# A change to a kernel

A Trainium2 kernel in raw Bass. Each change is traced through the code before it is run; then its result is given, and at the end why.

## The inputs

From the reference program:

~~~python
kernel_name = 'mk_vit_tower_cls_d1_tok_img256_r4_f965d7'
~~~

The reference program's inputs, by name, type and shape:

~~~text
x: float32 [32, 64, 64, 3]
cls_tok: float32 [1, 1, 64]
L0_tok_fc0_w: float32 [3, 32]
L0_tok_fc0_b: float32 [32]
L0_tok_sw0: float32 [32, 32, 20, 20]
L0_tok_cw0: float32 [32, 32]
L0_tok_cb0: float32 [32]
L0_tok_sw1: float32 [32, 32, 20, 20]
L0_tok_cw1: float32 [32, 32]
L0_tok_cb1: float32 [32]
L0_tok_sw2: float32 [32, 32, 20, 20]
L0_tok_cw2: float32 [32, 32]
L0_tok_cb2: float32 [32]
L0_tok_sw3: float32 [32, 32, 20, 20]
L0_tok_cw3: float32 [32, 32]
L0_tok_cb3: float32 [32]
L0_tok_fc1_w: float32 [32, 64]
L0_tok_fc1_b: float32 [64]
L0_tok_fc2_w: float32 [64, 1]
L0_tok_fc2_b: float32 [1]
L0_attn_w_qkv: float32 [64, 192]
L0_attn_b_qkv: float32 [192]
L0_attn_w_proj: float32 [64, 64]
L0_attn_b_proj: float32 [64]
L0_ffn_gate_w: float32 [64, 64]
L0_ffn_lattice_weights: float32 [64, 64, 64]
L0_ffn_out_w: float32 [64, 64]
L0_ffn_out_b: float32 [64]
L0_ffn_ln_g: float32 [64]
L0_ffn_ln_b: float32 [64]
~~~

## The kernel

This version passes the check below. Parts that the changes do not touch are left out, as marked.

~~~python
from contextlib import ExitStack
import concourse.bass as bass
from concourse import mybir
NIMG, GRID, CH, MODES, LAYERS = 32, 64, 32, 20, 4
FC = 64
RI = 2
B4 = 4
NG = 4
GIMG = B4 * NG
PASSES = NIMG // GIMG
PIX = GRID * GRID
BANK = 512
# ... lines 13 to 19 left out
ROUNDS = GIMG // 2
SPW = KYG * KOUT
N_MIX = (MIXB + 3) // 4
SETS = 2
RING = 5
SLOT = [0, 1, 2, 3, 4]
LAST = MODES - B4
FB = 4
EXPAND_AT = 4
BIAS = CH
DH0 = CH + 1
EH0 = DH0 + KOUT
TABLE = EH0 + 4 * Q
TOK = GRID + 1
HEADS, HD = 8, 8
EXPERTS, TOPK = 64, 6
RADIUS = 32
EH = EXPERTS // 2
EPS = 1e-5
NT = NIMG * TOK
BC = 4
NC = NIMG // BC
CT = BC * TOK
NZ = 5
ZT = NT // NZ
VH = HD + 1
LW = EXPERTS + 2
SENTINEL = -3.0e38
# ... lines 48 to 62 stand in the diff
    return 6 + (i - ROWS_AT - 22) // 2 if i in (ROWS_AT + 22, ROWS_AT + 24) else None
SELECTED = EXPERTS // 16
LAG = 3
TAIL_LOADS = 13
CONST_LOADS = 8
F32, BF16 = mybir.dt.float32, mybir.dt.bfloat16
ALU = mybir.AluOpType
ACT = mybir.ActivationFunctionType
AX = mybir.AxisListType
class Count:
    def __init__(self, sem, per_turn, unit=1, credit=0):
        self.sem, self.stride, self.unit, self.credit = sem, per_turn * unit, unit, credit
class Steps:
    def __init__(self, eng):
        self.eng, self.turn = eng, 0
    def wait(self, count, done):
        value = self.turn * count.stride + done * count.unit + count.credit
        if value > 0:
            self.eng.wait_ge(count.sem, value)
    def next(self):
        self.turn += 1
def vit_kernel(nc, coords_w, coords_c, expand0, fc0_t, tables, spec_w, fc1_w, fc1_b, fc2_w, fc2_b,
               w_qkv, b_qk, b_v, w_proj, b_proj, gate_w, w_expert, out_w, out_b, ln_g, ln_b, cls_rows,
               head_mask, outside, band4, dft_w, idft_w, ident_in,
               spec_scr, hid_scr, out):
    ctx = ExitStack()
    with ctx:
        def sb(name, shape, dt=F32):
            return ctx.enter_context(nc.sbuf_tensor(name, shape, dt))
        def sem(name):
            return ctx.enter_context(nc.semaphore(name))
        X = sb("X", [128, NG, B4, 4, 4, GRID])
        XC = sb("XC", [128, GIMG, 2, GRID])
# ... lines 96 to 125 left out
        GATE, WO, OB = sb("GATE", [GRID, EXPERTS]), sb("WO", [128, GRID]), sb("OB", [TOK, GRID])
        LNG, LNB = sb("LNG", [TOK, GRID]), sb("LNB", [TOK, GRID])
# ... lines 128 to 157 left out
        H = arena[0:TOK, 0:2048].rearrange("p (b d) -> p b d", b=NIMG)
        Y = arena[0:TOK, 2048:6144].rearrange("p (b t d) -> p b t d", b=NIMG, t=2)
# ... lines 160 to 177 left out
        LG = arena[0:TOK, 14272:14272 + NIMG * LW].rearrange("p (b e) -> p b e", b=NIMG)
        LR = MIXED[0:TOK, 640:640 + NIMG * LW].rearrange("p (b e) -> p b e", b=NIMG)
        SC = XC[0:TOK].rearrange("p b c w -> p (b c w)").rearrange("p (b e) -> p b e", b=NIMG)
        SC3 = [m.rearrange("p (b g t e) -> p b g t e", b=LB, g=2, t=3)
               for m in (arena[0:TOK, 10272:10272 + LB * 6 * EH], arena[0:TOK, 12352:12352 + LB * 6 * EH])]
        F = SC
        ZX = modes_mem[:, NT:NT + ZR * ZT].rearrange("p (r t) -> p r t", r=ZR)
        LT = modes_mem[:, 0:NT]
        PARTS3 = sw_mem[:, 0:NT].bitcast(BF16).rearrange("p (g t) -> p g t", g=2)
        REST = sw_mem[:, 6 * HT + 1024:6 * HT + 1024 + 2 * NT].rearrange("p (g t) -> p g t", g=2)
        WE = spec_mem[:, 0:EXPERTS // 2 * GRID].rearrange("p (e d) -> p e d", d=GRID)
        SEL = sw_mem[:, 6 * HT:6 * HT + 1024].bitcast(BF16).rearrange("p (e n) -> p e n", n=128)
        SQ = T1[0:TOK].rearrange("p s a b -> p (s a b)")[:, 0:NIMG * GRID].rearrange("p (b d) -> p b d", b=NIMG)
        M8 = spec_mem[0:TOK, 2560:2560 + NIMG * 8].rearrange("p (b e) -> p b e", b=NIMG)
        smx = sb("smx", [TOK, NIMG, HEADS])
        emx = sb("emx", [TOK, NIMG, HEADS])
        rden = sb("rden", [TOK, NIMG, HEADS])
        st = sb("st", [TOK, 4, NIMG])
        h_in, last_h_in, tail_w = sem("tokens_loaded"), sem("last_tokens_loaded"), sem("tail_weights_loaded")
        middle_h_in, wide_zeroed = sem("middle_tokens_loaded"), sem("qkv_rows_zeroed")
        hidden_tokens = hid_scr.rearrange("p g b (h w) -> h (p g b) w", w=GRID)
        keys_zeroed, probs_zeroed = sem("lower_keys_zeroed"), sem("lower_probabilities_zeroed")
        we_in, sel_ready, zeros_set = sem("expert_weights_loaded"), sem("selector_ready"), sem("part_zeros_set")
        nv_full, nv_ready, em_ready, nw_ready = sem("outside_full"), sem("outside_ready"), sem("exp_max_ready"), sem("outside_weighed")
        ones_set = sem("ones_set")
        high_ready, rest_ready, mid_ready, lo_ready = sem("high_ready"), sem("rest_ready"), sem("middle_ready"), sem("low_ready")
        dve_step = sem("dve_step")
        var_ready, dev_ready = sem("variance_ready"), sem("deviation_ready")
        centred, squared, y_ready = sem("centred"), sem("squared"), sem("layernorm_ready")
# ... lines 207 to 212 stand in the diff
        k_full, k_ready = sem("k_full"), sem("k_ready")
        v_full, v_ready = sem("v_full"), sem("v_ready")
        km_ready, s_full, s_ready = sem("masked_keys_ready"), sem("scores_full"), sem("scores_ready")
        max_ready, sub_ready, exp_ready = sem("max_ready"), sem("shifted_ready"), sem("exp_ready")
        pt_full, pt_ready = sem("pt_full"), sem("pt_ready")
        o_full, o_ready = sem("o_full"), sem("o_ready")
        ot_full, ot_ready = sem("ot_full"), sem("ot_ready")
        pj_full, pj_ready = sem("projected_full"), sem("projected_ready")
        lg_full, lg_ready = sem("logits_full"), sem("logits_ready")
        le_ready, lx_ready, sc_ready = sem("shifted_logits_ready"), sem("exp_logits_ready"), sem("expert_scores_ready")
        st_full = sem("st_full")
        gt_full, gt_ready = sem("gate_rows_full"), sem("gate_rows_ready")
        bc_full, zx_ready, zx_used = sem("broadcast_full"), sem("zx_ready"), sem("zx_used")
        lt_full, lt_ready = sem("lt_full"), sem("lt_ready")
        f_full, f_ready = sem("ffn_full"), sem("ffn_ready")
        out_ready, last_ready, out_stored = sem("out_ready"), sem("last_chunk_ready"), sem("out_stored")
        SPR = [PSALL[:, 2 * i:2 * i + 2, 0:4 * TOK] for i in range(2)]
        PTP = PSALL[:, 4:6, 0:4 * TOK]
        def straight(eng, d, x):
            at = 64 * x + RI * B4 * d
            eng.dma_start(MODE[0][at:at + RI * B4].rearrange("p y k o -> p y (k o)"),
                          MIXED[NG * x:128:2 * NG, d * MODES * CH:(d + 1) * MODES * CH]
                          ).then_inc(straight_in.sem, 16)
        def tail_sync(sp):
            sp.dma_start(H[1:TOK, NIMG - B4:], hidden_tokens[:, NIMG - B4:]).then_inc(last_h_in, 16)
            sp.dma_start(WE, w_expert).then_inc(we_in, 16)
            for k in range(LK):
                a = slice(k * LB, (k + 1) * LB)
                if k < LK - 1:
# ... lines 242 to 245 left out
            sp.wait_ge(out_stored, 16 * LK)
        def tail_tensor(pe):
# ... lines 248 to 277 left out
            for c in range(NC + 2):
                if c < NC:
# ... lines 280 to 282 left out
                    transposes(c, lambda b: Y[:, b, 0, :], GRID, PS[c % 2], yt_full)
                if 1 <= c <= NC:
# ... lines 285 to 287 left out
            def scores(b):
                if b == 0:
                    pe.wait_ge(q_ready, NC)
                    pe.wait_ge(k_ready, NC)
                    pe.wait_ge(v_ready, NC)
                    pe.wait_ge(yt_ready, NC)
                    pe.wait_ge(nv_ready, NC)
# ... lines 295 to 335 left out
            def gate_rows(c):
# ... lines 337 to 342 left out
                if c % 2 == 0:
                    pe.wait_ge(y_ready, LK + c * BC // LB + 1)
                if c:
                    pe.wait_ge(lg_ready, c)
                transposes(c, lambda b: Y[:, b].rearrange("p t d -> p (t d)"), 128, PS[7] if c < 2 else PS[0], gt_full)
            def gate_logits(c):
                pe.wait_ge(gt_ready, c + 1)
                for i in range(BC):
                    b = c * BC + i
                    m = pe.matmul((PS[7] if c < 2 else PS[1])[0:TOK, i * EXPERTS:(i + 1) * EXPERTS], YT[0:GRID, b * TOK:(b + 1) * TOK],
                                  GATE[:], start=True, stop=True)
                m.then_inc(lg_full, 1)
            def score_rows(c):
                if c == 0:
                    pe.wait_ge(o_ready, NC)
                    pe.wait_ge(pj_ready, NC)
                pe.wait_ge(sc_ready, 2 * (c * BC // LB + 1))
                if c:
                    pe.wait_ge(rest_ready, c)
                for i in range(BC):
                    b = c * BC + i
                    for g in range(2):
                        m = pe.transpose(PS[6 + g][0:3 * EH, i * TOK:(i + 1) * TOK],
                                         SC3[b // LB % 2][:, b % LB, g].rearrange("p t e -> p (t e)"), ident[0:TOK, 0:TOK])
                m.then_inc(st_full, 1)
            for i in range(TAIL_STEPS):
# ... lines 369 to 384 left out
                if i in (PARTS_AT, PARTS_AT + 2):
                    score_rows((i - PARTS_AT) // 2)
            pe.wait_ge(gt_ready, NC)
            pe.wait_ge(lg_ready, NC)
# ... lines 389 to 391 left out
            def broadcast(n):
                z, ep = n // PAIRS, n % PAIRS
                if ep == 0:
                    pe.wait_ge(lo_ready, -(-(z + 1) * ZT // CT))
                if n >= 4 and n % 2 == 0:
                    pe.wait_ge(zx_ready, n // 2 - 1)
                m = pe.matmul(PS[n % 4][:, 0:ZT], SEL[:, ep % (EH // 2), :], PARTS3[:, 2 * ep // EH, z * ZT:(z + 1) * ZT],
                              start=True, stop=True)
                if n % 2:
                    m.then_inc(bc_full, 1)
            def expert_products(n):
                z, ep = n // PAIRS, n % PAIRS
                pe.wait_ge(zx_ready, n // 2 + 1)
                if ep == 0 and z >= 2:
                    pe.wait_ge(lt_ready, z - 1)
                for i in range(2):
                    m = pe.matmul(PS[4 + z % 2][64 * i:64 * i + GRID, 0:ZT], WE[:, ep + i, :], ZX[:, (n + i) % ZR, :],
                                  start=(ep == 0), stop=(ep == PAIRS - 2), tile_position=(0, 64 * i), skip_group_check=True)
                m.then_inc(zx_used, 1)
            def output_projection(c):
                pe.wait_ge(lt_ready, -(-(c + 1) * CT // ZT))
                if c == 0:
                    pe.wait_ge(rest_ready, NC)
                if c >= 2:
                    pe.wait_ge(f_ready, c - 1)
                for i in range(BC):
                    b = c * BC + i
                    m = pe.matmul(PS[6 + c % 2][0:TOK, i * GRID:(i + 1) * GRID], LT[:, b * TOK:(b + 1) * TOK], WO[:],
                                  start=True, stop=True)
                m.then_inc(f_full, 1)
            for n in range(0, NZ * PAIRS + 4, 2):
                if n in PROJECT_AT:
                    output_projection(PROJECT_AT.index(n))
                if n < NZ * PAIRS:
                    broadcast(n)
                    broadcast(n + 1)
# ... lines 428 to 435 stand in the diff
            act.wait_ge(tail_w, 16 * TAIL_LOADS)
            def feature_rows(c, rows, done):
                act.wait_ge(yt_full, done + c + 1)
                nc.scalar.copy(YT[0:rows, c * CT:(c + 1) * CT], PS[c % 2][0:rows, 0:CT]).then_inc(yt_ready, 1)
            def deviation(n, k):
                a = slice(k * LB, (k + 1) * LB)
                act.wait_ge(var_ready, n * LK + k + 1)
                nc.scalar.activation(st[:, 2, a], st[:, 1, a], ACT.Sqrt).then_inc(dev_ready, 1)
            def mask_keys(c, heads):
                for h in heads:
                    nc.scalar.activation(KM[:, c % 2, h, :], KT[:, c * CT:(c + 1) * CT], ACT.Copy,
                                         scale=HM[:, h:h + 1]).then_inc(km_ready, 1)
            for k in range(LK - 1):
                deviation(0, k)
            feature_rows(0, GRID, 0)
            for c in range(NC):
                if c == 3:
                    deviation(0, LK - 1)
                    act.wait_ge(k_ready, 1)
                if c >= 4:
                    mask_keys(0, range(2 * (c - 4), 2 * (c - 3)))
                if c + 1 < NC:
                    feature_rows(c + 1, GRID, 0)
                act.wait_ge(q_full, c + 1)
                nc.scalar.activation(QT[:, c * CT:(c + 1) * CT], PS[2][0:GRID, 0:CT], ACT.Identity, bias=BQK[:, 0:1]
                                     ).then_inc(q_ready, 1)
                act.wait_ge(k_full, c + 1)
                nc.scalar.activation(KT[:, c * CT:(c + 1) * CT], PS[3][0:GRID, 0:CT], ACT.Identity, bias=BQK[:, 1:2]
# ... lines 464 to 466 left out
            outside_sums_out(act, NC - 1)
            act.wait_ge(k_ready, NC)
            def exp_logits(k):
                a = slice(k * LB, (k + 1) * LB)
                act.wait_ge(le_ready, k + 1)
                nc.scalar.activation(SC[:, a], SC[:, a], ACT.Exp).then_inc(lx_ready, 1)
# ... lines 473 to 475 left out
            def gate_logits_out(c):
                act.wait_ge(lg_full, c + 1)
                if c == 0:
                    act.wait_ge(km_ready, HEADS * NC)
                nc.scalar.copy(LG[:, c * BC:(c + 1) * BC, 0:EXPERTS],
                               (PS[7] if c < 2 else PS[1])[0:TOK, 0:BC * EXPERTS].rearrange("p (b e) -> p b e", b=BC)).then_inc(lg_ready, 1)
            def high_part(c):
                t = slice(c * CT, (c + 1) * CT)
                act.wait_ge(st_full, c + 1)
                nc.scalar.copy(PARTS3[0:3 * EH, :, t], PSALL[0:3 * EH, 6:8, 0:CT]).then_inc(high_ready, 1)
            def middle_part(c):
                t = slice(c * CT, (c + 1) * CT)
                act.wait_ge(rest_ready, c + 1)
                nc.scalar.copy(PARTS3[0:2 * EH, :, t], REST[0:2 * EH, :, t]).then_inc(mid_ready, 1)
            for i in range(TAIL_STEPS):
                if i < NIMG - BC:
                    c, r = i // BC, i % BC
                    if r == 0 and c:
                        act.wait_ge(s_full, c * BC)
                    mask_keys(c + 1, range(2 * r, 2 * r + 2))
                if 1 <= i <= NIMG:
                    b = i - 1
                    act.wait_ge(sub_ready, b + 1)
                    nc.scalar.activation(PR[:, b % 4], PR[:, b % 4], ACT.Exp).then_inc(exp_ready, 1)
                    if b % BC == BC - 1:
                        a = slice(b - BC + 1, b + 1)
                        nc.scalar.activation(emx[:, a], smx[:, a], ACT.Exp, scale=-1.0).then_inc(em_ready, 1)
                if i >= LAG and i - LAG < NIMG:
                    b = i - LAG
                    act.wait_ge(pt_full, b + 1)
                    if b >= 2:
                        act.wait_ge(o_full, b - 1)
                    nc.scalar.copy(PT[:, b % 2].rearrange("p (a h) t -> p a (h t)", a=2), PTP[0:TOK]).then_inc(pt_ready, 1)
                if LAG + 1 < i < NIMG + LAG + 2 and (i - LAG - 2) % BC == BC - 1:
                    turn_out(act, (i - LAG - 2) // BC)
                if LN_STEP + 7 <= i < LN_STEP + 7 + LK * LB and (i - LN_STEP - 7) % LB == 0:
                    deviation(1, (i - LN_STEP - 7) // LB)
                if rows_step(i - 1) is not None:
                    gate_logits_out(rows_step(i - 1))
                if rows_step(i) is not None:
                    gate_rows_out(rows_step(i))
                if i == CHOICE_AT + 2:
                    exp_logits(0)
                if i in (PARTS_AT, PARTS_AT + 2):
                    high_part((i - PARTS_AT) // 2)
                if i in (PARTS_AT + 3, PARTS_AT + 5):
# ... lines 522 to 534 stand in the diff
                nc.scalar.copy(LT[:, z * ZT:(z + 1) * ZT], PS[4 + z % 2][:, 0:ZT]).then_inc(lt_ready, 1)
            deviation(2, LK - 1)
        def outside_sums_out(act, c):
            act.wait_ge(nv_full, c + 1)
            nc.scalar.copy(NV[:, c * BC:(c + 1) * BC, :], PS[5 + c % 2][0:TOK, 0:BC * GRID].rearrange("p (b d) -> p b d", b=BC)
                           ).then_inc(nv_ready, 1)
# ... lines 541 to 546 stand in the diff
                a = slice(k * LB, (k + 1) * LB)
                pool.wait_ge(centred, n * LK + k + 1)
                nc.gpsimd.tensor_tensor(Y[:, a, 1, :] if n < 2 else SQ[:, a], TMP[:, a], TMP[:, a], ALU.mult).then_inc(squared, 1)
            pool.wait_ge(mix_full.sem, PASSES * LAYERS * mix_full.stride)
            nc.gpsimd.memset(KMZ[GRID:128], 0.0).then_inc(keys_zeroed, 1)
            pool.wait_ge(keys_zeroed, 1)
            nc.gpsimd.memset(PTZ[GRID:128], 0.0).then_inc(probs_zeroed, 1)
            pool.wait_ge(probs_zeroed, 1)
            for g in range(2):
                nc.gpsimd.memset(PARTS3[3 * EH:128, g], 0.0).then_inc(zeros_set, 1)
                pool.wait_ge(zeros_set, g + 1)
            for k in range(LK):
                square(0, k)
            def residual_and_bias(k):
                a = slice(k * LB, (k + 1) * LB)
                nc.gpsimd.tensor_tensor(H[:, a], H[:, a], BP[:].unsqueeze(1).broadcast_to([TOK, LB, GRID]), ALU.add).then_inc(hb_ready, 1)
            def weigh_outside(c):
                a = slice(c * BC, (c + 1) * BC)
                pool.wait_ge(em_ready, c + 1)
                nc.gpsimd.tensor_tensor(NV[:, a].rearrange("p b (h e) -> p (b h) e", h=HEADS),
                                        NV[:, a].rearrange("p b (h e) -> p (b h) e", h=HEADS),
                                        emx[:, a].rearrange("p b h -> p (b h)").unsqueeze(2).broadcast_to([TOK, BC * HEADS, HD]),
                                        ALU.mult).then_inc(nw_ready, 1)
            def chosen_scores(k):
# ... lines 571 to 578 stand in the diff
                pool.wait_ge(weighed, c // 2 + 1)
                t = slice(c * CT, (c + 1) * CT)
                pool.wait_ge(mid_ready, c + 1)
                nc.gpsimd.tensor_tensor(PARTS3[0:EH, :, t], REST[0:EH, :, t], PARTS3[0:EH, :, t], ALU.subtract).then_inc(lo_ready, 1)
            pool.wait_ge(nv_ready, NC)
            for i in range(TAIL_STEPS):
                if i < NIMG:
                    pool.wait_ge(max_ready, i + 1)
                    nc.gpsimd.tensor_tensor(PR[:, i % 4], PR[:, i % 4],
                                            smx[:, i, :].unsqueeze(2).broadcast_to([TOK, HEADS, TOK]),
                                            ALU.subtract).then_inc(sub_ready, 1)
                if i < 3 * SELECTED:
                    r, e = EH * (i // SELECTED), i % SELECTED * 8
                    pool.wait_ge(sub_ready, i + 1)
                    nc.gpsimd.tensor_copy(SEL[r:r + EH].rearrange("p a n -> p (a n)").rearrange("p (e n) -> p e n", e=EH)[:, e:e + 8],
                                          ident[r:r + EH, r + e:r + e + 8].unsqueeze(2).broadcast_to([EH, 8, GRID])
                                          ).then_inc(sel_ready, 1)
                    pool.wait_ge(sel_ready, i + 1)
                if i == 3 * SELECTED:
                    pool.wait_ge(sub_ready, i + 1)
                    nc.gpsimd.memset(SEL[3 * EH:128], 0.0).then_inc(sel_ready, 1)
                    pool.wait_ge(sel_ready, i + 1)
                if i < NIMG and i % LB == 5:
                    residual_and_bias(i // LB)
                if BC <= i <= NIMG and i % BC == min(1, NIMG - i):
                    weigh_outside(i // BC - 1)
                if LN_STEP < i < LN_STEP + LK * LB and (i - LN_STEP - 3) % LB == 0:
                    square(1, (i - LN_STEP - 3) // LB)
                if i == CHOICE_AT + 5:
# ... lines 608 to 622 stand in the diff
                    a = slice(k * LB, (k + 1) * LB)
                    pool.wait_ge(ln_ready, k + 1)
                    nc.gpsimd.tensor_tensor(TMP[:, a], TMP[:, a], LNG[:].unsqueeze(1).broadcast_to([TOK, LB, GRID]), ALU.mult
                                            ).then_inc(scaled, 1)
                    pool.wait_ge(scaled, k + 1)
                    nc.gpsimd.tensor_tensor(TMP[:, a], TMP[:, a], H[:, a], ALU.add).then_inc(out_ready, 1)
        def tail_vector(dve):
            steps = [0]
            def link(ins):
                steps[0] += 1
                ins.then_inc(dve_step, 1)
                dve.wait_ge(dve_step, steps[0])
            def over(x, n=LB):
                return x.unsqueeze(2).broadcast_to([TOK, n, GRID])
            def rows(x, n):
                return x.unsqueeze(1).broadcast_to([TOK, n, GRID])
            def centre(src, k):
                a = slice(k * LB, (k + 1) * LB)
                link(nc.vector.reduce_sum(st[:, 0, a], src[:, a], AX.X))
                link(nc.vector.tensor_scalar(st[:, 0, a], st[:, 0, a], 1.0 / GRID, None, ALU.mult))
                nc.vector.tensor_tensor(TMP[:, a], src[:, a], over(st[:, 0, a]), ALU.subtract).then_inc(centred, 1)
            def variances(squares, n, k):
                a = slice(k * LB, (k + 1) * LB)
                dve.wait_ge(squared, n * LK + k + 1)
                link(nc.vector.reduce_sum(st[:, 1, a], squares[:, a], AX.X))
                nc.vector.tensor_scalar(st[:, 1, a], st[:, 1, a], 1.0 / GRID, EPS, ALU.mult, ALU.add).then_inc(var_ready, 1)
            def deviations(n, k):
                a = slice(k * LB, (k + 1) * LB)
                dve.wait_ge(dev_ready, n * LK + k + 1)
                link(nc.vector.reciprocal(st[:, 3, a], st[:, 2, a]))
                return a
            def first_norm(k):
                a = deviations(0, k)
                nc.vector.tensor_tensor(Y[:, a, 0, :], TMP[:, a], over(st[:, 3, a]), ALU.mult).then_inc(y_ready, 1)
            def in_head(m):
                if m in (9, 10):
# ... lines 659 to 661 left out
                    centre(H, m - 9)
                if m in (11, 12):
                    variances(Y[:, :, 1, :], 0, m - 11)
                if m == 15:
                    dve.wait_ge(middle_h_in, 16)
                    centre(H, 2)
            def tail():
                dve.wait_ge(tail_w, 16 * TAIL_LOADS)
                variances(Y[:, :, 1, :], 0, 2)
                for k in range(LK - 1):
                    first_norm(k)
                nc.vector.memset(V[:, :, :, HD:VH], 1.0).then_inc(ones_set, 1)
                for c in range(NC):
                    heads = lambda x: x.rearrange("p b (h e) -> p b h e", h=HEADS)
                    if c == 2:
                        dve.wait_ge(last_h_in, 16)
                        centre(H, LK - 1)
                        variances(Y[:, :, 1, :], 0, LK - 1)
                    if c == 4:
                        first_norm(LK - 1)
                    dve.wait_ge(v_full, c + 1)
                    nc.vector.tensor_tensor(V[:, c * BC:(c + 1) * BC, :, 0:HD],
                                            heads(PS[4][0:TOK, 0:BC * GRID].rearrange("p (b d) -> p b d", b=BC)),
                                            heads(rows(BV[:], BC)), ALU.add).then_inc(v_ready, 1)
                def attended(c):
                    a = slice(c * BC, (c + 1) * BC)
                    heads = lambda x: x.rearrange("p b (h e) -> p (b h) e", h=HEADS)
                    sums = PS[6][0:TOK, 0:BC * HEADS * VH].rearrange("p (n e) -> p n e", e=VH)
                    inverse = rden[:, a, :].rearrange("p b h -> p (b h)")
                    dve.wait_ge(o_full, (c + 1) * BC)
                    nc.vector.reciprocal(inverse.unsqueeze(2), sums[:, :, HD:VH])
                    dve.wait_ge(nw_ready, c + 1)
                    link(nc.vector.tensor_tensor(heads(O[:, a, :]), sums[:, :, 0:HD], heads(NV[:, a, :]), ALU.subtract))
                    nc.vector.tensor_tensor(heads(O[:, a, :]), heads(O[:, a, :]),
                                            inverse.unsqueeze(2).broadcast_to([TOK, BC * HEADS, HD]), ALU.mult).then_inc(o_ready, 1)
                def residual(c):
                    a = slice(c * BC, (c + 1) * BC)
                    dve.wait_ge(pj_full, c + 1)
                    dve.wait_ge(hb_ready, c * BC // LB + 1)
                    nc.vector.tensor_tensor(H[:, a, :], PS[7][0:TOK, 0:BC * GRID].rearrange("p (b d) -> p b d", b=BC),
                                            H[:, a, :], ALU.add).then_inc(pj_ready, 1)
                def choice(k, step):
                    a = slice(k * LB, (k + 1) * LB)
                    if step == 0:
                        dve.wait_ge(lg_ready, (k + 1) * LB // BC)
# ... lines 707 to 716 stand in the diff
                            m = nc.vector.match_replace(LR[:, b, :], M8[:, b, :], LG[:, b, :], -SENTINEL)
                        link(m)
                    if step == 4:
                        nc.vector.tensor_tensor(TMP[:, a], LR[:, a, 0:EXPERTS], LG[:, a, 0:EXPERTS], ALU.not_equal).then_inc(chosen, 1)
                    if step == 6:
# ... lines 722 to 733 stand in the diff
                    nc.vector.tensor_tensor(REST[0:2 * EH, :, t], PSALL[0:2 * EH, 6:8, 0:CT], PARTS3[0:2 * EH, :, t], ALU.subtract
                                            ).then_inc(rest_ready, 1)
                for i in range(TAIL_STEPS):
                    if i < NIMG:
                        dve.wait_ge(s_full, i + 1)
                        if i >= 4:
                            dve.wait_ge(pt_full, i - 3)
                        nc.vector.tensor_tensor(
                            PR[:, i % 4].rearrange("p (a h) t -> p a (h t)", a=2), SPR[i % 2][0:TOK],
                            BAND4[:].unsqueeze(1).broadcast_to([TOK, 2, 4 * TOK]), ALU.mult).then_inc(s_ready, 1)
                        dve.wait_ge(s_ready, i + 1)
                        nc.vector.reduce_max(smx[:, i, :], PR[:, i % 4], AX.X).then_inc(max_ready, 1)
                    if LAG + 1 <= i <= NIMG + LAG and (i - LAG - 1) % BC == BC - 1:
                        attended((i - LAG - 1) // BC)
                    if LAG + 2 < i < NIMG + LAG + 3 and (i - LAG - 3) % BC == BC - 1:
                        residual((i - LAG - 3) // BC)
                    if i >= LN_STEP:
                        k, step = (i - LN_STEP) // LB, (i - LN_STEP) % LB
                        a, past = slice(k * LB, (k + 1) * LB), slice((k - 1) * LB, k * LB)
                        if k < LK and step == 0:
                            dve.wait_ge(pj_ready, (k + 1) * LB // BC)
                            nc.vector.reduce_sum(st[:, 0, a], H[:, a], AX.X).then_inc(sum_ready, 1)
                        if k < LK and step == 1:
                            dve.wait_ge(sum_ready, k + 1)
                            nc.vector.tensor_scalar(st[:, 0, a], st[:, 0, a], 1.0 / GRID, None, ALU.mult).then_inc(mean_ready, 1)
                        if k < LK and step == 2:
                            dve.wait_ge(mean_ready, k + 1)
                            nc.vector.tensor_tensor(TMP[:, a], H[:, a], over(st[:, 0, a]), ALU.subtract).then_inc(centred, 1)
                        if k < LK and step == 5:
                            dve.wait_ge(squared, LK + k + 1)
                            nc.vector.reduce_sum(st[:, 1, a], Y[:, a, 1, :], AX.X).then_inc(square_sum_ready, 1)
                        if k < LK and step == 6:
                            dve.wait_ge(square_sum_ready, k + 1)
                            nc.vector.tensor_scalar(st[:, 1, a], st[:, 1, a], 1.0 / GRID, EPS, ALU.mult, ALU.add).then_inc(var_ready, 1)
                        if 0 < k <= LK and step == 0:
                            dve.wait_ge(dev_ready, LK + k)
                            nc.vector.reciprocal(st[:, 3, past], st[:, 2, past]).then_inc(inverse_ready, 1)
                        if 0 < k <= LK and step in (1, 2):
                            at = slice((k - 1) * LB + (step - 1) * BC, (k - 1) * LB + step * BC)
                            dve.wait_ge(inverse_ready, k)
                            nc.vector.tensor_tensor(Y[:, at], TMP[:, at].unsqueeze(2).broadcast_to([TOK, BC, 2, GRID]),
                                                    st[:, 3, at].unsqueeze(2).unsqueeze(3).broadcast_to([TOK, BC, 2, GRID]), ALU.mult
                                                    ).then_inc(half_ready if step == 1 else y_ready, 1)
                    if i == CHOICE_AT - 1:
                        dve.wait_ge(ho_out.sem, PASSES * ho_out.stride)
                        link(nc.vector.memset(LG[:, :, EXPERTS:LW], SENTINEL))
                    if CHOICE_AT <= i <= CHOICE_AT + 8:
                        choice(0, i - CHOICE_AT)
                    if i in (PARTS_AT + 2, PARTS_AT + 4):
# ... lines 783 to 790 stand in the diff
                def centre_last(k):
                    dve.wait_ge(f_ready, (k + 1) * LB // BC)
                    centre(F, k)
                def finish_last(k):
                    variances(SQ, 2, k)
                    a = deviations(2, k)
                    nc.vector.tensor_tensor(TMP[:, a], TMP[:, a], over(st[:, 3, a]), ALU.mult).then_inc(ln_ready, 1)
                for n in range(0, NZ * PAIRS, 2):
                    z = n // PAIRS
                    dve.wait_ge(bc_full, n // 2 + 1)
                    if n >= ZR:
                        dve.wait_ge(zx_used, (n - ZR) // 2 + 1)
                    nc.vector.tensor_tensor(ZX[:, n % ZR:n % ZR + 2, :], PSALL[:, n % 4:n % 4 + 2, 0:ZT],
# ... lines 804 to 814 stand in the diff
                        centre_last(CENTRE_AT.index(n))
                    if n in FINISH_AT:
                        finish_last(FINISH_AT.index(n))
                for c in range(len(ADD_AT), NC):
                    add_projection(c)
                centre_last(LK - 1)
                finish_last(LK - 1)
                a = slice(NIMG - LB, NIMG)
                dve.wait_ge(ln_ready, LK)
                link(nc.vector.tensor_tensor(TMP[:, a], TMP[:, a], rows(LNG[:], LB), ALU.mult))
                nc.vector.tensor_tensor(TMP[:, a], TMP[:, a], H[:, a], ALU.add).then_inc(last_ready, 1)
            return in_head, tail
        block = ctx.enter_context(nc.Block())
        @block.sync
        def _(sp):
            def load_coords(p):
                sp.dma_start(COORDS.rearrange("p s h u c v -> p (s h u c v)"), coords_w[p]).then_inc(xw_in.sem, 16)
                sp.dma_start(XC[:].rearrange("p b c w -> p (b c w)"), coords_c[p]).then_inc(xc_in.sem, 16)
            load_coords(0)
            for dst, src in [(DW, dft_w), (TABLES, tables)]:
                sp.dma_start(dst[:], src).then_inc(first_consts, 16)
            for dst, src in [(E0, expand0), (F0, fc0_t), (EW, idft_w), (ident, ident_in),
                             (W1, fc1_w), (B1, fc1_b), (W2, fc2_w), (B2, fc2_b)]:
                sp.dma_start(dst[:], src).then_inc(consts, 16)
            sp.wait_ge(ring_zeroed, 1)
            turn, passes = Steps(sp), Steps(sp)
            def load_piece(kxd, layer):
                slot = SLOT[kxd]
                if slot in SLOT[:kxd]:
                    turn.wait(piece_used, SLOT.index(slot) + 1)
                else:
                    turn.wait(piece_used, -SLOT[::-1].index(slot))
# ... lines 847 to 875 left out
            for p in range(PASSES):
# ... lines 877 to 884 left out
                for n in range(NG):
                    if p == PASSES - 1 and n == 1:
                        sp.wait_ge(ho_out.sem, ho_out.stride)
                        sp.dma_start(H[0:1], cls_rows).then_inc(h_in, 16)
                        sp.dma_start(H[1:TOK, 0:GIMG], hidden_tokens[:, 0:GIMG]).then_inc(h_in, 16)
                    if p == PASSES - 1 and n == NG - 1:
                        sp.wait_ge(ho_out.sem, ho_out.stride + 128 * n)
                        sp.dma_start(H[1:TOK, GIMG:NIMG - B4], hidden_tokens[:, GIMG:NIMG - B4]).then_inc(middle_h_in, 16)
# ... lines 893 to 902 left out
        def _(pe):
            pe.sem_inc(piece_used.sem, piece_used.credit)
            pe.sem_inc(x_full.sem, x_full.credit)
# ... lines 906 to 1013 left out
            def pointwise(l, n, t):
                for half in range(2):
# ... lines 1016 to 1019 left out
                    for z in range(2):
                        p, bank = 2 * z + half, PS[2 * half + z]
                        row = slice(Q * p, Q * p + Q)
                        for q in range(4):
                            col = slice(Q * q, Q * q + Q)
# ... lines 1025 to 1131 left out
        def _(act):
            act.sem_inc(x_ready.sem, x_ready.credit)
# ... lines 1134 to 1194 left out
        def _(dve):
# ... lines 1196 to 1198 left out
            dve.sem_inc(g_ready.sem, g_ready.credit)
# ... lines 1200 to 1251 left out
            for p in range(PASSES):
# ... lines 1253 to 1260 left out
                for m in range(GIMG):
# ... lines 1262 to 1268 left out
                    nc.vector.tensor_scalar(HO[:, m % 4, :], PS[m % 2], B2[:, 0:1], None, ALU.add
# ... lines 1270 to 1275 left out
        def _(pool):
# ... lines 1277 to 1280 left out
            for dst, src in [(WQKVZ[0:GRID], w_qkv), (BQK, b_qk), (BV, b_v), (WP, w_proj), (BP, b_proj), (GATE, gate_w),
                             (WO, out_w), (OB, out_b), (LNG, ln_g), (LNB, ln_b), (HM, head_mask),
# ... lines 1283 to 1287 left out
def constants():
# ... lines 1289 to 1316 left out
    band = (np.abs(np.subtract.outer(np.arange(TOK), np.arange(TOK))) <= RADIUS).astype(f)
# ... lines 1318 to 1323 left out
def layout(inputs):
# ... lines 1325 to 1366 left out
    d["w_expert"] = ffn["lattice_weights"].reshape(EXPERTS // 2, 128, GRID).transpose(1, 0, 2)
# ... lines 1368 to 1387 left out
~~~

## The check

Each version is built for the chip and then run in the instruction-level simulator with its race detector on. The run must end, and the outputs must be finite and agree with the reference within bounds. A version can fail by a data race, a semaphore race, a deadlock, NaN or inf, wrong values, a read of memory that it has not written, or a refusal by the build. The simulator fills memory that was never written with NaN and refuses most reads of bytes that still belong to an earlier tile. The race detector takes semaphore waits and drains, with what follows from them, as order. Queue order serves between TensorE's matmuls and transposes, except in the row-tile case below; on another engine it does not order a compute instruction's write after an earlier compute instruction's read, whatever the distance. It also counts as data races, when nothing orders them, two engines on one PSUM bank and 32-partition quadrant, reads included; two matmuls from different row tiles of one tiling mode into one bank and quadrant; and two Pool instructions in which different Q7 cores both read or both write the same 16 partitions, the cores being counted from each operand's start partition. A wait on an engine's compute instruction covers its earlier compute instructions. Most reads of SBUF or PSUM bytes last written under another tensor's name are refused, padding included.

## Change 1, to the kernel above

~~~diff
--- before.py
+++ after.py
@@ -48,15 +48,16 @@
 LB = 8
 LK = NIMG // LB
 PAIRS = EXPERTS // 2
-PROJECT_AT = [(k + 2) * PAIRS + 8 + 2 * i for k in range(LK - 1) for i in range(LB // BC)]
+OUTPUT_AT = [84, 104, 136]
+PROJECT_AT = [n + 2 * i for n in OUTPUT_AT for i in range(LB // BC)]
 ADD_AT = [n + 2 for n in PROJECT_AT]
-CENTRE_AT = [(k + 2) * PAIRS + 14 for k in range(LK - 1)]
-FINISH_AT = [(k + 2) * PAIRS + 20 for k in range(LK - 1)]
+CENTRE_AT = [n + 6 for n in OUTPUT_AT]
+FINISH_AT = [n + 12 for n in OUTPUT_AT]
 ZR = 6
 LN_STEP = 13
 ROWS_AT, CHOICE_AT, PARTS_AT = 26, 32, 40
 TAIL_STEPS = 52
-CHOICE_PAIR = [None, 0, 10, 20]
+CHOICE_PAIRS = [None] + [[first + s * span // 12 for s in range(13)] for first, span in ((0, 12), (13, 14), (28, 12))]
 def rows_step(i):
     if i <= ROWS_AT + 5 * BC:
         return (i - ROWS_AT) // BC if i >= ROWS_AT and (i - ROWS_AT) % BC == 0 else None
@@ -207,6 +208,7 @@
         hb_ready, hl_ready, ob_ready = sem("residual_and_bias_ready"), sem("residual_and_shift_ready"), sem("output_bias_ready")
         sum_ready, mean_ready, square_sum_ready = sem("sums_ready"), sem("means_ready"), sem("square_sums_ready")
         inverse_ready, half_ready = sem("inverse_deviations_ready"), sem("first_half_normalized")
+        top_ready, weight_ready = sem("top_scores_ready"), sem("score_weights_ready")
         chosen, weighed, ln_ready, scaled = sem("chosen"), sem("chosen_weighed"), sem("last_layernorm_ready"), sem("last_scaled")
         yt_full, yt_ready = sem("yt_full"), sem("yt_ready")
         q_full, q_ready = sem("q_full"), sem("q_ready")
@@ -428,8 +430,9 @@
                 if n >= 4:
                     expert_products(n - 4)
                 for k in range(1, LK):
-                    if n // 2 - CHOICE_PAIR[k] in (9, 11):
-                        score_rows(2 * k + (n // 2 - CHOICE_PAIR[k]) // 11)
+                    for s in (9, 11):
+                        if n // 2 == CHOICE_PAIRS[k][s]:
+                            score_rows(2 * k + s // 11)
             for c in range(len(PROJECT_AT), NC):
                 output_projection(c)
         def tail_scalar(act):
@@ -522,13 +525,13 @@
                     middle_part((i - PARTS_AT) // 4)
             exp_logits(1)
             for z in range(NZ):
-                for k in ([1], [2, 3])[z] if z < 2 else []:
+                for k in [z + 1] if z + 1 < LK else []:
                     high_part(2 * k)
                     middle_part(2 * k)
                     high_part(2 * k + 1)
+                    middle_part(2 * k + 1)
                     if k + 1 < LK:
                         exp_logits(k + 1)
-                    middle_part(2 * k + 1)
                 if z >= 2:
                     deviation(2, z - 2)
                 act.wait_ge(zx_used, (z + 1) * PAIRS // 2)
@@ -541,6 +544,14 @@
         def turn_out(act, c):
             act.wait_ge(ot_full, c + 1)
             nc.scalar.copy(OT[:, c % 2, :], PS[7][0:GRID, 0:CT]).then_inc(ot_ready, 1)
+        def shifted_logits(eng, k):
+            a = slice(k * LB, (k + 1) * LB)
+            eng.tensor_tensor(SC[:, a], LG[:, a, 0:EXPERTS], M8[:, a, 0:1].broadcast_to([TOK, LB, EXPERTS]), ALU.subtract
+                              ).then_inc(le_ready, 1)
+        def thrice_scores(eng, k, g):
+            a, thrice = slice(k * LB, (k + 1) * LB), [TOK, LB, 3, EH]
+            eng.tensor_tensor(SC3[k % 2][:, :, g], SC[:, a, g * EH:(g + 1) * EH].unsqueeze(2).broadcast_to(thrice),
+                              st[:, 3, a].unsqueeze(2).unsqueeze(3).broadcast_to(thrice), ALU.mult).then_inc(sc_ready, 1)
         def tail_pool(pool):
             pool.wait_ge(tail_w, 16 * TAIL_LOADS)
             def square(n, k):
@@ -571,8 +582,6 @@
                 a = slice(k * LB, (k + 1) * LB)
                 pool.wait_ge(chosen, k + 1)
                 pool.wait_ge(lx_ready, k + 1)
-                if k:
-                    pool.wait_ge(lo_ready, 2 * k)
                 nc.gpsimd.tensor_tensor(SC[:, a], SC[:, a], TMP[:, a], ALU.mult
                                         ).then_inc(weighed, 1)
             def low_part(c):
@@ -608,15 +617,32 @@
                     chosen_scores(0)
                 if i in (PARTS_AT + 4, PARTS_AT + 6):
                     low_part((i - PARTS_AT) // 6)
+            def output_bias(k):
+                a = slice(k * LB, (k + 1) * LB)
+                pool.wait_ge(lo_ready, 2 * k + 2)
+                nc.gpsimd.tensor_tensor(F[:, a], Y[:, a, 0, :], OB[:].unsqueeze(1).broadcast_to([TOK, LB, GRID]), ALU.add
+                                        ).then_inc(ob_ready, 1)
+            def residual_and_shift(k):
+                a = slice(k * LB, (k + 1) * LB)
+                nc.gpsimd.tensor_tensor(H[:, a], H[:, a], LNB[:].unsqueeze(1).broadcast_to([TOK, LB, GRID]), ALU.add
+                                        ).then_inc(hl_ready, 1)
             for k in range(1, LK):
+                pool.wait_ge(top_ready, k + 1)
+                pool.wait_ge(lo_ready, 2 * k)
+                shifted_logits(nc.gpsimd, k)
+                output_bias(k - 1)
                 chosen_scores(k)
+                pool.wait_ge(weight_ready, k + 1)
+                if k >= 2:
+                    pool.wait_ge(st_full, LB // BC * (k - 1))
+                for g in range(2):
+                    thrice_scores(nc.gpsimd, k, g)
+                residual_and_shift(k - 1)
                 low_part(2 * k)
                 low_part(2 * k + 1)
-            pool.wait_ge(lo_ready, NC)
-            whole = [TOK, NIMG, GRID]
-            nc.gpsimd.tensor_tensor(H, H, LNB[:].unsqueeze(1).broadcast_to(whole), ALU.add).then_inc(hl_ready, 1)
-            nc.gpsimd.tensor_tensor(F, Y[:, :, 0, :], OB[:].unsqueeze(1).broadcast_to(whole), ALU.add).then_inc(ob_ready, 1)
-            pool.wait_ge(hl_ready, 1)
+            output_bias(LK - 1)
+            residual_and_shift(LK - 1)
+            pool.wait_ge(hl_ready, LK)
             for k in range(LK):
                 square(2, k)
                 if k < LK - 1:
@@ -707,10 +733,10 @@
                         for b in range(k * LB, (k + 1) * LB):
                             m = nc.vector.max(M8[:, b, :], LG[:, b, 0:EXPERTS])
                         link(m)
+                        dve.sem_inc(top_ready, 1)
                     if step == 1:
-                        link(nc.vector.tensor_tensor(SC[:, a], LG[:, a, 0:EXPERTS],
-                                                     M8[:, a, 0:1].broadcast_to([TOK, LB, EXPERTS]), ALU.subtract))
-                        dve.sem_inc(le_ready, 1)
+                        if k == 0:
+                            shifted_logits(nc.vector, k)
                         link(nc.vector.memset(M8[:, a, TOPK:8], SENTINEL))
                     if step in (2, 3):
                         for b in range(k * LB + (step - 2) * BC, k * LB + (step - 1) * BC):
@@ -722,12 +748,9 @@
                         dve.wait_ge(weighed, k + 1)
                         link(nc.vector.reduce_sum(st[:, 0, a], SC[:, a], AX.X))
                         link(nc.vector.reciprocal(st[:, 3, a], st[:, 0, a]))
-                    if step in (7, 8):
-                        if k >= 2:
-                            dve.wait_ge(st_full, LB // BC * (k - 1))
-                        g, thrice = step - 7, [TOK, LB, 3, EH]
-                        nc.vector.tensor_tensor(SC3[k % 2][:, :, g], SC[:, a, g * EH:(g + 1) * EH].unsqueeze(2).broadcast_to(thrice),
-                                                st[:, 3, a].unsqueeze(2).unsqueeze(3).broadcast_to(thrice), ALU.mult).then_inc(sc_ready, 1)
+                        dve.sem_inc(weight_ready, 1)
+                    if step in (7, 8) and k == 0:
+                        thrice_scores(nc.vector, k, step - 7)
                 def rest(c):
                     t = slice(c * CT, (c + 1) * CT)
                     dve.wait_ge(high_ready, c + 1)
@@ -783,8 +806,8 @@
                         rest((i - PARTS_AT) // 4)
                 def add_projection(c):
                     a = slice(c * BC, (c + 1) * BC)
-                    if c == 0:
-                        dve.wait_ge(ob_ready, 1)
+                    if c * BC % LB == 0:
+                        dve.wait_ge(ob_ready, c * BC // LB + 1)
                     dve.wait_ge(f_full, c + 1)
                     nc.vector.tensor_tensor(F[:, a, :], PS[6 + c % 2][0:TOK, 0:BC * GRID].rearrange("p (b d) -> p b d", b=BC),
                                             F[:, a, :], ALU.add).then_inc(f_ready, 1)
@@ -804,11 +827,12 @@
                                             YT[:, z * ZT:(z + 1) * ZT].unsqueeze(1).broadcast_to([128, 2, ZT]), ALU.mult
                                             ).then_inc(zx_ready, 1)
                     for k in range(1, LK):
-                        step = n // 2 - CHOICE_PAIR[k]
-                        if 0 <= step <= 8:
-                            choice(k, step)
-                        if step in (10, 12):
-                            rest(2 * k + step // 12)
+                        if n // 2 in CHOICE_PAIRS[k]:
+                            step = CHOICE_PAIRS[k].index(n // 2)
+                            if step <= 8:
+                                choice(k, step)
+                            if step in (10, 12):
+                                rest(2 * k + step // 12)
                     if n in ADD_AT:
                         add_projection(ADD_AT.index(n))
                     if n in CENTRE_AT:
~~~

### Trace

**Step 1. The diff, in order.**
- Schedules: OUTPUT_AT, PROJECT_AT, ADD_AT, CENTRE_AT, FINISH_AT; CHOICE_PAIRS replaces CHOICE_PAIR.
- Two semaphores: top_ready, weight_ready.
- PE: `score_rows` placed by CHOICE_PAIRS (banks 6, 7).
- ACT: one choice group per z for z = 0, 1, 2; `middle_part(2k+1)` before `exp_logits(k+1)`.
- `shifted_logits` and `thrice_scores` shared: DVE for k = 0, Pool for k ≥ 1 (SC, LG, M8, SC3, st; le_ready, sc_ready).
- Pool: the lo_ready wait leaves `chosen_scores`; `output_bias` and `residual_and_shift` become per-k (F, Y, OB, H, LNB; ob_ready, hl_ready).
- DVE: two `sem_inc` calls, a removed link at step 1, ob_ready waits per k, step lookup by list.

**Step 2. Schedule numbers.** Pairs for k=1 are 0..12. For k=2, `13 + s*14//12` gives 13,14,15,16,17,18,20,21,22,23,24,25,27, with no duplicate that `index` could hide. For k=3 they are 28..40. No groups overlap. PROJECT_AT is 84,86,104,106,136,138; ADD_AT 86,88,106,108,138,140; CENTRE_AT 90,110,142; FINISH_AT 96,116,148. All are even and below 160, so none is skipped. Chunks 6 and 7 go to the trailing loops.

**Step 3. Can the PE projections block?** `lt_ready >= ceil((c+1)*260/416)` gives 1,2,2,3,4,4,5,5. The `zx_used` counts 16, 32, 48, 64, 80 are complete after PE n = 34, 66, 98, 130, 162. Chunk 1 at 86 needs 2, chunk 3 at 106 needs 3, chunk 4 at 136 needs 4; each follows its source. Chunk 0 at 84 also needs rest_ready 8; rest(7) is at DVE pair 40, n=80, and needs only the broadcast of n=80. Broadcasts at n = 32, 64, 96, 128 need lo_ready 4, 5, 7, 8; the matching rests are at n = 24, 48, 76, 80. No cycle here.

**Step 4. Does ACT cross-wait?** For z=0: exp_logits(1), high(2), middle(2), high(3), middle(3), exp_logits(2), then zx_used 16. exp_logits(2) needs le_ready 3, thus Pool's top_ready 3 (DVE n=26) and lo_ready 4, which needs mid_ready 4. That copy now stands before exp_logits(2); the old order would have closed a cycle. PE first needs lt_ready 1 at expert product 64 (PE n=68), so it is free at 26. For z=1, high(4) needs score_rows(4) at PE n=46; its sc_ready 6 follows weight_ready 3 at DVE n=40, which needs exp_logits(2), already issued. exp_logits(3) needs top_ready 4 (n=56) and lo_ready 6, middle(5) being ahead. For z=2, high(6) and high(7) follow PE n=74 and 78; sc_ready 8 follows DVE n=68 and exp_logits(3), both earlier.

**Step 5. Last norm.** DVE at n=96 waits dev_ready 9. ACT reaches deviation(2,0) in z=2 before its zx_used 48 wait, and of `lt_ready` PE's product 96 needs only 2. At 116, deviation(2,1) follows LT copy 2 (zx_used 48, PE n=98). At 148, deviation(2,2) follows zx_used 64 (n=130). Pool's square(2,0) needs its loop finished: low_part(7) follows DVE n=80, before centring at 90. This closes in time.

**Step 6. Pool k=1.** It waits top_ready 2 (DVE n=0) and lo_ready 2, shifts, adds output bias 0, then needs chosen 2 (n=8) and lx_ready 2. DVE step 6 (n=12) waits weighed 2 and afterwards gives weight_ready 2. Pool then writes SC3, and PE's score_rows(2) at pair 9 has sc_ready 4. Each leg waits on an earlier instruction of the other.

**Step 7. F is SC: does `output_bias(k-1)` destroy scores still in use?** Readers of SC[k-1] are the reduction and `thrice_scores(k-1)`, on DVE for 0 and on Pool otherwise. Pool's own queue order would not order this write after its read, and the Trainium skill warns that consecutive Pool instructions are no barrier between cores. `pool.wait_ge(lo_ready, 2 * k + 2)` closes it: low parts of that chunk follow middle, rest, high, st_full and sc_ready. DVE's addition waits `ob_ready, c * BC // LB + 1`: 1, 2, 3, 4 at c = 0, 2, 4, 6.

**Step 8. RAW on Pool.** The shift writes SC; ACT waits le_ready and `chosen_scores` waits lx_ready. That product is read by `thrice_scores` after weight_ready, which DVE gives after waiting weighed and after the linked reciprocal. top_ready likewise follows link's wait, so it is a completion signal rather than a bare trailing increment. LG reaches Pool through DVE's lg_ready wait. All these Pool operands start at partition 0, so each core keeps the same 16 partitions.

**Step 9. Removed link for k=0.** The shift reads M8 column 0 while the next memset writes columns 6 and 7: different bytes, although interleaved. The passing kernel already lets ACT write strided column slices of PARTS3 while PE reads others, so interleaving is not itself an overlap. For k ≥ 1 Pool reads the same column 0, which no later instruction rewrites. DVE's later SC read waits weighed.

**Step 10. Mixed increments.** Could Pool's le_ready satisfy ACT's wait for 1? Pool's first comes after lo_ready 2, which follows ACT's high parts, behind exp_logits(0). Pool's sc_ready for k=1 comes after lo_ready 2 too, hence after score_rows(0) and (1) passed their wait for 2. Ordered in both cases.

**Step 11. SC3, st and H.** SC3[0] is rewritten for k=2 after st_full 2, SC3[1] for k=3 after st_full 4. SC3[1]'s first Pool write follows lx_ready 2 and weight_ready 2 (DVE n=12 has seen bc_full 7), so all engines have left the step loop and its arena aliases, those on omitted lines included. st row 3 is rewritten at n ≥ 96, after the sc_ready chain through rest(7). H[k-1] is shifted after DVE's second norm has finished reading it. `hl_ready, LK` precedes Pool's final additions; DVE's last addition is behind squared 12, issued after that wait.

**Step 12. Banks and legality.** Banks 6 and 7 pass from scores to projection by rest_ready 8; rests waited for ACT's high copies. Chunks c ≥ 2 wait f_ready c-1. Pool's operands in `shifted_logits` and `thrice_scores` are all SBUF, fp32, at most three free dimensions, as DVE used. Two more semaphores give no visible overrun; the full count cannot be formed from the printed lines.

**Step 13. Forecast.** No fault was found. The riskiest new access is the per-chunk F write over SC, closed by the `lo_ready` wait in `output_bias`; next is ACT's exp_logits before its LT copy, closed by the moved `middle_part`. The version should pass.

Verdict before the run: it passes the check (chance of passing: 88 in 100).

### Result

The version passed the check. It also gave the right result on a Trainium2 chip.

## Why change 1 passed

A near version deadlocked:

~~~text
DeadlockException: Deadlock detected!
simulate(): machine quiescent with 53 timeline(s) still parked — deadlock:
  core 0 I-11156: parked on SemWait { wait: SyncWait { sync_type: semaphore, id: 208, ant_name: Some("st_full"), wait_mode: sem_ge_imm, wait_value: Some(7), wait_reg: None }, receive_overhead_ns: 8 }
  core 0 I-12538: parked on SemWait { wait: SyncWait { sync_type: semaphore, id: 211, ant_name: Some("broadcast_full"), wait_mode: sem_ge_imm, wait_value: Some(37), wait_reg: None }, receive_overhead_ns: 11 }
[cut]
~~~

From that version to this one:

~~~diff
--- before.py
+++ after.py
@@ -49,8 +49,9 @@
 LK = NIMG // LB
 PAIRS = EXPERTS // 2
-PROJECT_AT = [(k + 2) * PAIRS + 8 + 2 * i for k in range(LK - 1) for i in range(LB // BC)]
+OUTPUT_AT = [84, 104, 136]
+PROJECT_AT = [n + 2 * i for n in OUTPUT_AT for i in range(LB // BC)]
 ADD_AT = [n + 2 for n in PROJECT_AT]
-CENTRE_AT = [(k + 2) * PAIRS + 14 for k in range(LK - 1)]
-FINISH_AT = [(k + 2) * PAIRS + 20 for k in range(LK - 1)]
+CENTRE_AT = [n + 6 for n in OUTPUT_AT]
+FINISH_AT = [n + 12 for n in OUTPUT_AT]
 ZR = 6
 LN_STEP = 13
~~~

The place most easily broken is the first output projection. `output_projection(0)` opens the reuse of banks 6 and 7 (it writes bank 6 itself, and chunk 1 writes bank 7) and therefore waits `pe.wait_ge(rest_ready, NC)`, which is 8. `CHOICE_PAIRS[3]` ends at pair 40, so `rest(7)` is issued by DVE at n = 80. `OUTPUT_AT = [84, 104, 136]` puts that projection at PE n = 84, after `score_rows(6)` at 74, `score_rows(7)` at 78 and the broadcast at 80.

The near version kept the old formula, whose first value is 72. PE stops there, before the broadcast of 72. It has given 36 `bc_full` increments, and `rest_ready` can reach only 6. DVE at n = 72 waits for 72 // 2 + 1 = 37: the message's `broadcast_full` wait of 37. `score_rows(6)` at 74 is never issued, so `high_part(6)` waits for `st_full` 7, the other printed wait. The parked PE instruction is in the cut part, so its place as the third side is likely, though the counts fit.

The deciding rule comes from the code: each engine issues its stream in order, so a wait must not stand ahead of an instruction on the same engine that its increments depend on.

The trace in hindsight. The forecast was right. Step 3 decided it: rest(7) at n = 80 precedes the projection at 84.

Step 3 is false in "needs only the broadcast of n=80". DVE's multiply there also waits `zx_used` (80 - 6) // 2 + 1 = 38, given at PE n = 78, and `rest(7)` waits `high_ready` 8, which needs `score_rows(7)` at PE n = 78. Both precede 84, so the close stands.

The other recounted numbers hold. Step 9 leans partly on "The passing kernel already lets ACT write strided column slices"; its real ground is the disjoint M8 columns. Step 11 touches arena aliases on left-out lines and step 12 a semaphore total that is not printed; the pass settles both for the simulator, and the chip result was right.

Step 13 ranks the F write first, while the near run shows the projection schedule as the tighter point.

To carry over. When a work schedule inside a shared software pipeline is stretched, recompute the issue point of the last producer that each full-count wait needs, and check that the waiting engine has already issued everything that producer depends on.
